# A change to a kernel

A Trainium2 kernel in raw Bass for eight cores. Each change is traced through the code before it is run; then its result is given, and at the end why.

## The inputs

From the reference program:

~~~python
kernel_name = 'mk_seq_preln_d1_jaxref_2048_bbcdf7'
def setup_inputs(seed: int = 0):
    np.random.seed(seed)
    _w = jnp.asarray
    def _L0_attn_setup():
        import jax, jax.numpy as jnp
        import numpy as np
        N_HEAD = 16
        N_KV_HEAD = 4
        HEAD_DIM = 128
        N_EMBD = 2048
        ROPE_BASE = 100000.0
        EPS = 1e-06
        MASK_VAL = -10000.0
        def _rope_tables(t, dtype):
            half = HEAD_DIM // 2
            inv_freq = 1.0 / ROPE_BASE ** (jnp.arange(half, dtype=jnp.float32) / half)
            freqs = jnp.arange(t, dtype=jnp.float32)[:, None] * inv_freq[None, :]
            return (jnp.cos(freqs).astype(dtype), jnp.sin(freqs).astype(dtype))
        def _apply_rope(x, cos, sin):
            x1, x2 = jnp.split(x, 2, axis=-1)
            c = cos[None, :, None, :]
            s = sin[None, :, None, :]
            return jnp.concatenate([x1 * c + x2 * s, -x1 * s + x2 * c], axis=-1)
        def _rms_norm(x):
            return x * jax.lax.rsqrt(jnp.mean(jnp.square(x), axis=-1, keepdims=True) + EPS)
        key = jax.random.key(seed)
        ks = jax.random.split(key, 5)
        b, t = (2, 2048)
        std = 0.02
        return {'x': jax.random.normal(ks[0], (b, t, N_EMBD), dtype=jnp.float32), 'wq': jax.random.normal(ks[1], (N_EMBD, N_HEAD * HEAD_DIM), dtype=jnp.float32) * std, 'wk': jax.random.normal(ks[2], (N_EMBD, N_KV_HEAD * HEAD_DIM), dtype=jnp.float32) * std, 'wv': jax.random.normal(ks[3], (N_EMBD, N_KV_HEAD * HEAD_DIM), dtype=jnp.float32) * std, 'wo': jax.random.normal(ks[4], (N_EMBD, N_EMBD), dtype=jnp.float32) * std}
    _L0_attn_in = _L0_attn_setup()
    def _L0_ffn_setup():
        import jax, jax.numpy as jnp
        import numpy as np
        DIM_IN = 2048
        DIM_HIDDEN = 8192
        key = jax.random.key(seed)
        k_x, k_g, k_u, k_d = jax.random.split(key, 4)
        s_in = 1.0 / np.sqrt(DIM_IN)
        s_hid = 1.0 / np.sqrt(DIM_HIDDEN)
        x = jax.random.normal(k_x, (4, 2048, DIM_IN), dtype=jnp.float32)
        w_gate = jax.random.uniform(k_g, (DIM_HIDDEN, DIM_IN), jnp.float32, -s_in, s_in)
        w_up = jax.random.uniform(k_u, (DIM_HIDDEN, DIM_IN), jnp.float32, -s_in, s_in)
        w_down = jax.random.uniform(k_d, (DIM_IN, DIM_HIDDEN), jnp.float32, -s_hid, s_hid)
        return {'x': x, 'w_gate': w_gate, 'w_up': w_up, 'w_down': w_down}
    _L0_ffn_in = _L0_ffn_setup()
    _d = {
        "L0_attn_x": _L0_attn_in["x"],
        "L0_attn_wq": _L0_attn_in["wq"],
        "L0_attn_wk": _L0_attn_in["wk"],
        "L0_attn_wv": _L0_attn_in["wv"],
        "L0_attn_wo": _L0_attn_in["wo"],
        "L0_ffn_w_gate": _L0_ffn_in["w_gate"],
        "L0_ffn_w_up": _L0_ffn_in["w_up"],
        "L0_ffn_w_down": _L0_ffn_in["w_down"],
    }
    _x0 = _d["L0_attn_x"]
    _d["L0_attn_x"] = jax.random.normal(jax.random.fold_in(jax.random.key(seed), 1), (4, 4096, 2048), dtype=_x0.dtype)
    del _x0
    return _d
~~~

## The kernel

This version passes the check below. Parts that the changes do not touch are left out, as marked.

~~~python
import numpy as np
import ml_dtypes
from contextlib import ExitStack
from collections import namedtuple
import concourse.bass as bass
import concourse.mybir as mybir
from concourse.bass_utils import run_bass_kernel_spmd
F32 = mybir.dt.float32
BF16 = mybir.dt.bfloat16
AF = mybir.ActivationFunctionType
ALU = mybir.AluOpType
BF = ml_dtypes.bfloat16
EPS_LN = 1e-5
EPS_RMS = 1e-6
ROPE_BASE = 100000.0
SCALE = float(np.float32(1.0) / np.sqrt(np.float32(128.0)))
B, T, D, NH, NKV, DH = 4, 4096, 2048, 16, 4, 8192
NS = 4
DK = D // 128
HC = DH // 128
NCORE = 2 * B
RING = 6
LEAD = 3
NPROB = 6
# ... lines 25 to 36 left out
def host_inputs(x, wq, wk, wv, wo, wg, wu, wd):
# ... lines 38 to 54 left out
        "eps": np.tile(np.array([[EPS_LN, EPS_RMS, 1.0] + [0.0] * 5], np.float32), (128, 1)),
# ... lines 56 to 62 left out
    for c in range(NCORE):
# ... lines 64 to 69 left out
        m["xo"] = np.ascontiguousarray(
            xT[:, own_tokens(ct)].reshape(DK, 128, NS, 512).transpose(2, 0, 1, 3))
        co, si = cosT[:, order], sinT[:, order]
        m["cs"] = np.ascontiguousarray(
# ... lines 74 to 86 stand in the diff
Unit = namedtuple("Unit", "u kind g a half bank prev num piece")
# ... lines 88 to 94 stand in the diff
        self.units = []
        self.pieces = []
# ... lines 97 to 100 left out
        self.k_of_pair = {}
        self.k_of_step = {}
        self.make_units()
# ... lines 104 to 119 stand in the diff
            num[s] += 1
            if piece is not None:
                self.piece_end[piece] = u
            return u
        def piece(name, i):
            self.pieces.append((name, i))
            self.piece_end.append(None)
            return len(self.pieces) - 1
# ... lines 128 to 159 stand in the diff
            self.q_unit[1, h] = unit("Q", 1, h, 0, w)
            self.q_pair[0, h] = self.q_pair[1, h] = pair("Q01", 0, h)
        self.window_end = [len(self.units)]
# ... lines 163 to 168 stand in the diff
            for h in range(NH):
                self.q_unit[j + 1, h] = unit("Q", j + 1, h, 0, piece("q", h))
# ... lines 171 to 206 left out
    def add(self, *it):
        self.items.append(it)
    def push(self, due, key, fn):
        self.pending.append((due, key, fn))
    def flush(self):
        again = True
        while again:
            again = False
            for i, (due, key, fn) in enumerate(self.pending):
                if due <= self.t:
                    del self.pending[i]
                    fn()
                    again = True
                    break
# ... lines 221 to 227 left out
    def dma(self, ready, us):
        self.td = max(self.td, ready) + us
        return self.td + 2.0
    def act(self, ready, us):
        self.ta = max(self.ta, ready) + us
        return self.ta
    def dve(self, ready, us):
        self.tv = max(self.tv, ready) + us
        return self.tv
# ... lines 237 to 239 left out
    def load_piece(self):
        w = self.loaded
        self.loaded += 1
        self.add("LW", w)
        self.pool(0, 1.0)
        self.at_piece[w] = self.dma(self.t, 4.8)
    def load_x(self, g):
        def one(dk):
            def fn():
                self.add("LX", g, dk)
                self.pool(0, 1.0)
                self.at_x[g] = self.dma(self.t, 2.4)
            return fn
        for dk in range(DK):
# ... lines 254 to 256 left out
        self.at_v[g] = self.dma(self.t, 19.0)
# ... lines 258 to 278 left out
    def force_pair(self, p):
        for q in range(self.pairs_done, p + 1):
            self.force(("sq", q))
            self.force(("rs", q))
            self.force(("rm", q))
    def unit_ready(self, u):
        un = self.units[u]
# ... lines 286 to 290 left out
        if un.kind == "X":
            r = max(r, self.at_x.get(un.g, 1e9))
            if any(k[:2] == ("lx", un.g) for _, k, _ in self.pending):
# ... lines 294 to 300 stand in the diff
        if un.kind == "O":
            r = max(r, self.at_y.get(un.g, 1e9))
        return r
    def before_unit(self, u):
        un = self.units[u]
# ... lines 306 to 308 left out
        if un.kind in "KQV":
# ... lines 310 to 317 left out
    def after_unit(self, u):
        un = self.units[u]
        t = self.t
        if un.kind == "X":
            if un.half == 0 and un.a == 0:
# ... lines 323 to 333 stand in the diff
                self.force_pair(p - 2)
            self.add("ROPE", u)
            self.free[u] = self.dve(t, 2.0)
            self.add("ADD", u)
            due = self.pool(self.tv, 1.2)
            if un.num % 2:
# ... lines 340 to 345 stand in the diff
                if un.g == 1:
                    for o in range(NOP):
                        self.add("OLD", o)
# ... lines 349 to 354 stand in the diff
            self.add("OST", u)
            if un.num + NOP < NS * DK:
                self.add("OLD", un.num + NOP)
        while self.loaded < len(self.pieces) and self.piece_end[self.loaded - RING] <= u:
            self.load_piece()
        if un.kind == "Q" and un.a == NH - 1 and un.g in (0, 2, 3):
            self.load_x({0: 2, 2: 3, 3: 4}[un.g])
        if un.kind == "O" and un.a == DK - 1 and un.g < 2:
            self.load_v(un.g + 2)
    def group_stats(self, g):
        t0 = self.ta
        if g == 4:
# ... lines 367 to 370 left out
            def one(dk):
                def fn():
                    self.add("LN", dk)
                    self.dve(0, 2.3)
                    if dk == DK - 1:
                        for i in range(2 * NRAW):
                            self.add("FP", i)
                return fn
# ... lines 379 to 385 stand in the diff
        self.at_r[g] = self.act(self.tv, 2.3)
# ... lines 387 to 396 left out
        for dk in range(DK):
            self.push(t0 + gap * dk, ("cn", g, dk), cn(dk))
    def fill(self, nmm, forced):
        done = 0
        while done < nmm and self.pos < self.limit:
            u = self.pos
            un = self.units[u]
            if self.mm == 0:
                if forced:
                    self.before_unit(u)
                r = self.unit_ready(u)
                if r > self.t:
                    if not forced:
                        return done
                    if r < 1e8:
                        self.t = r
                self.before_unit(u)
            lo = self.mm
            hi = DK if un.kind == "C" else min(DK, lo + min(nmm - done, 8))
            if un.kind == "X" and un.a == 1:
                for i in range(self.xsq, min(DK, hi + 2)):
                    self.add("XSQ", u, i)
                    self.act(0, 0.55)
                    self.xsq = i + 1
            self.add("MM", u, lo, hi)
            self.t += (hi - lo) * (0.03 if un.kind == "C" else MMT)
            done += hi - lo
            self.mm = hi
            if hi == DK:
                self.mm = 0
                self.xsq = 0
                self.pos += 1
                self.after_unit(u)
            self.flush()
        return done
# ... lines 432 to 487 left out
    def run(self):
# ... lines 489 to 492 left out
        self.pos = self.mm = self.xsq = 0
        self.loaded = 0
        self.at_piece, self.at_x, self.at_c, self.at_v, self.at_y, self.at_p = {}, {}, {}, {}, {}, {}
# ... lines 496 to 525 stand in the diff
        n0 = len(self.steps)
        ends = [sum(1 for s in self.steps if s.j <= j) for j in range(NS)]
# ... lines 528 to 551 left out
        for dk in range(DK):
# ... lines 553 to 570 left out
def A(t, off, dims):
    return bass.AP(t, off, [list(d) for d in dims])
class Chain:
    def __init__(self, sem):
        self.sem = sem
        self.n = 0
    def mark(self, instr):
        instr.then_inc(self.sem, 1)
        self.n += 1
def build_program():
    plan = Plan()
    units, steps, pairs, batches = plan.units, plan.steps, plan.pairs, plan.batches
    nc = bass.Bass("TRN2", target_bir_lowering=False)
    dram = {}
    for name, shape, dt in [
        ("xg", [NS, DK, 128, 1024], F32), ("xo", [NS, DK, 128, 512], F32),
        ("wq", [NH, 128, 2048], F32), ("wk", [NKV, 128, 2048], F32),
        ("wv", [128, DK * 512], F32), ("wo", [DK, 128, 2048], F32),
# ... lines 589 to 595 stand in the diff
    scr_o1 = nc.dram_tensor("scr_o1", [NS, DK, 128, 512], F32, kind="Internal").ap()
    scr_xn = nc.dram_tensor("scr_xn", [128, DK, 1024], BF16, kind="Internal").ap()
    es = ExitStack()
    def sem(name):
        return es.enter_context(nc.semaphore(name))
    place = [16512]
    def sb(name, ncol, dt=F32, at=None):
        off = place[0] if at is None else at
        t = nc.alloc_sbuf_tensor_at(name, [128, ncol], dt, offset=off)
        if at is None:
# ... lines 606 to 620 stand in the diff
        gated = sb("gated", HC * 1024, BF16, kv_at)
# ... lines 622 to 625 left out
        xb = sb("xb", DK * 1024, BF16, kv_at + 32768)
        qy_at = place[0]
        qy2 = sb("qy2", 2 * 8192, BF16)
        qy = [qy2[:, 0:8192], qy2[:, 8192:16384]]
        ring = [sb(f"ring{i}", 2048, BF16) for i in range(RING)]
        probs = [sb(f"probs{i}", 1024, BF16) for i in range(NPROB)]
        tail_at = place[0]
        t1 = [sb("t1a", 1024), sb("t1b", 1024)]
        t2 = [sb("t2a", 512), sb("t2b", 512)]
        sq = sb("sq", 2048, BF16)
        rinv = sb("rinv", 1024)
        cc = sb("cc", 1024)
        ss = sb("ss", 1024)
        hi = sb("hi", 512, BF16)
        lo = sb("lo", 512, BF16)
        yc = sb("yc", 512)
# ... lines 642 to 645 left out
        cco, sso = op[2], op[3]
        xgs = [xa, xb, xa, xa, xa]
# ... lines 648 to 663 left out
        ps = es.enter_context(nc.psum_tensor("ps", [128, 4096], F32))
        def bank(i, n=1):
            return ps[:, i * 512:(i + n) * 512]
        psY, psR = 4, 5
        d_con = sem("d_con")
# ... lines 669 to 674 stand in the diff
        d_os = [sem(f"d_os{i}") for i in range(NOP)]
# ... lines 676 to 678 left out
        t_un = sem("t_un")
        t_sc = sem("t_sc")
# ... lines 681 to 683 left out
        t_xc = sem("t_xc")
        a_ex = sem("a_ex")
        a_sq = sem("a_sq")
        a_xs = sem("a_xs")
        a_ri = sem("a_ri")
        a_xe = sem("a_xe")
        a_ce = sem("a_ce")
        a_vv = sem("a_vv")
# ... lines 692 to 699 left out
        v_rp = sem("v_rp")
        v_rm = sem("v_rm")
        v_oa = sem("v_oa")
        v_cn = sem("v_cn")
        v_ln = sem("v_ln")
        v_var = sem("v_var")
# ... lines 706 to 715 stand in the diff
        seen = 0
        for un in units:
# ... lines 718 to 748 left out
        def token_sums(e, q):
            blk2 = [[DK * 1024, 128], [8192, 2], [1024, 2], [1, 512]]
            at = 2 * q * 1024
            e.tensor_tensor(A(xt, 4096 + 2 * q * 512, [[12288, 128], [4096, 2], [512, 2], [1, 512]]),
                            A(xa, at, blk2), A(xa, at + 512, blk2), ALU.add)
            one = [[DK * 1024, 128], [1024, 2], [1, 512]]
            v_chain.mark(e.tensor_tensor(A(xt, 2 * q * 512, [[12288, 128], [512, 2], [1, 512]]),
                                         A(xa, at, one), A(xa, at + 8192 + 512, one), ALU.add))
            e.wait_ge(v_ch, v_chain.n)
            mid = A(xa, at + 512, [[DK * 1024, 128], [7680, 2], [1024, 2], [1, 512]])
            e.tensor_tensor(mid, mid, A(xa, at + 8704, [[DK * 1024, 128], [-8704, 2], [1024, 2], [1, 512]]),
                            ALU.subtract).then_inc(v_xt, 1)
        t_p = sem("t_p")
        def own(t, off, width):
            return A(t, off, [[width, 128], [128, 8], [1, 64]])
# ... lines 764 to 774 stand in the diff
                if un.kind == "K":
# ... lines 776 to 784 left out
            xnum = {u: i for i, u in enumerate(xx_units)}
            for it in plan.items:
                if it[0] == "MM":
                    un, first, end = units[it[1]], it[2], it[3]
                    if first == 0:
                        if un.prev is not None:
                            pv = units[un.prev]
                            e.wait_ge(copied[pv.kind], pv.num + 1)
                        if un.piece is not None:
# ... lines 794 to 804 stand in the diff
                            e.wait_ge(a_st, un.g + 1)
                            for m in range(8):
                                lhsT, rhs = part(un, m)
                                mm = e.matmul(ps[:, un.bank * 512 + m:un.bank * 512 + m + 1], lhsT, rhs,
                                              start=True, stop=True)
# ... lines 810 to 838 stand in the diff
                        b0 = (k % 2) * 1024 + c
                        kh = (st.h // 4) * 1024 + m * 128
                        mm = e.matmul(ps[:, b0:b0 + n], kT[g][:, kh:kh + 128],
                                      qy[st.j % 2][:, st.h * 512 + q0:st.h * 512 + q0 + n],
                                      start=True, stop=True)
# ... lines 844 to 851 stand in the diff
                    for i in range(2):
                        s = (p % 2) * 1024 + i * 512
                        mm = e.matmul(ps[:, (k % 2) * 1024 + i * 512:(k % 2) * 1024 + i * 512 + 512],
                                      ones, sq[:, s:s + 512], start=True, stop=True)
                    mm.then_inc(t_sc, 1)
                elif it[0] == "PV":
# ... lines 858 to 860 left out
                    else:
                        e.wait_ge(a_ex, plan.k_of_step[st.n] + 1)
                    if st.first:
# ... lines 864 to 869 stand in the diff
                        mm = e.matmul(ps[:, psY * 512 + q0:psY * 512 + q0 + n],
# ... lines 871 to 873 left out
                    mm.then_inc(t_pv, 1)
                elif it[0] == "SUM":
# ... lines 876 to 881 stand in the diff
                            lhs, pr[:, c:c + n], start=start, stop=stop)
                    if bt[0].masked:
# ... lines 884 to 889 left out
                        for i, (qd, pr, (_, c, q0, n, _m)) in enumerate(parts):
                            mm = quarter(qd, ones32, pr, c, q0, n,
# ... lines 892 to 905 left out
        def attention_scalar(e):
            ch = a_chain
            e.wait_ge(d_con, 32)
            nxs = 0
            for it in plan.items:
                if it[0] == "EXP":
# ... lines 912 to 915 left out
                    e.activation(probs[st.n % NPROB][:, 0:st.ncol],
                                 ps[:, (k % 2) * 1024:(k % 2) * 1024 + st.ncol],
                                 AF.Exp, scale=SCALE).then_inc(a_ex, 1)
                elif it[0] == "SQ":
                    p = it[1]
                    e.wait_ge(p_ad, 2 * p + 2)
# ... lines 922 to 928 stand in the diff
                    k, p = it[1], it[2]
                    e.wait_ge(t_sc, k + 1)
                    if p:
                        e.wait_ge(v_rm, p)
                    e.activation(rinv[:, :], ps[:, (k % 2) * 1024:(k % 2) * 1024 + 1024], AF.Ln,
                                 bias=eps_rms, scale=1.0 / 128.0).then_inc(a_ex, 1)
                    e.wait_ge(a_ex, k + 1)
                    e.activation(rinv[:, :], rinv[:, :], AF.Exp, scale=-0.5).then_inc(a_ri, 1)
                elif it[0] == "XSQ":
# ... lines 938 to 948 stand in the diff
                            for q in range(4):
                                e.wait_ge(d_x[un.g][q], 64 * x_turn[un.g])
                            e.wait_ge(t_un, xx_units[i - 1] + 1)
                            if all_pairs_before[un.u]:
                                e.wait_ge(t_sc, plan.k_of_pair[all_pairs_before[un.u] - 1] + 1)
                        if dk >= 4:
                            e.wait_ge(t_xc, 15 * i + dk - 3)
                        s = dk % 4
                    off = dk * 1024 + un.half * 512
# ... lines 958 to 972 stand in the diff
                    e.activation(rcol[:, un.g * 8:un.g * 8 + 8], bank(un.bank)[:, 0:8],
                                 AF.Copy).then_inc(a_ce, 1)
                elif it[0] == "RST":
# ... lines 976 to 978 left out
                    e.wait_ge(a_sl, ch.n)
                    e.activation(t1[1][:, :], t1[1][:, :], AF.Exp, scale=-0.5).then_inc(a_st, 1)
# ... lines 981 to 997 left out
        def attention_vector(e):
# ... lines 999 to 1001 left out
            for it in plan.items:
# ... lines 1003 to 1030 left out
                elif it[0] == "ROPE":
                    un = units[it[1]]
                    p, half = un.num // 2, un.num % 2
                    ta, tb = t1[p % 2], t2[half]
# ... lines 1035 to 1038 left out
                    elif un.g == 0:
                        c0, s0 = cco[:, :], sso[:, :]
                    else:
# ... lines 1042 to 1047 stand in the diff
                        e.wait_ge(p_ad, un.num - 1)
                    b0 = un.bank * 512
# ... lines 1050 to 1065 left out
                elif it[0] == "RM":
# ... lines 1067 to 1074 left out
                    elif pa.kind == "Q01":
                        e.wait_ge(t_un, plan.group_end["V", 1] + 1)
                        dst = A(qy2, pa.a * 512, [[2 * 8192, 128], [8192, 2], [1, 512]])
                        src = A(t1[pa.p % 2], 0, [[1024, 128], [512, 2], [1, 512]])
                        mul = A(rinv, 0, [[1024, 128], [512, 2], [1, 512]])
                    else:
                        e.wait_ge(t_un, plan.group_end["V", pa.g] + 1)
                        dst = qy[pa.g % 2][:, pa.a * 512:pa.a * 512 + 1024]
                        src, mul = t1[pa.p % 2][:, :], rinv[:, :]
                    tt(dst, src, mul, ALU.mult).then_inc(v_rm, 1)
                elif it[0] == "OADD":
                    un = units[it[1]]
                    i = un.num % NOP
                    e.wait_ge(t_un, un.u + 1)
                    e.wait_ge(d_ol[i], 16 * (un.num // NOP + 1))
# ... lines 1090 to 1099 stand in the diff
                    if g:
                        e.wait_ge(v_rm, all_pairs_before[xx_units[2 * g]])
                    ch.mark(tt(rinv[:, :], t1[0][:, :], t1[0][:, :], ALU.mult))
                    e.wait_ge(v_ch, ch.n)
                    tt(t1[1][:, :], t1[1][:, :], rinv[:, :], ALU.subtract).then_inc(v_var, 1)
                elif it[0] == "TAB":
                    g = it[1]
# ... lines 1107 to 1122 stand in the diff
                        e.wait_ge(a_st, 5)
# ... lines 1124 to 1127 left out
                    e.wait_ge(v_ch, ch.n)
                    tt(x, rinv[:, :], t1[1][:, :], ALU.mult).then_inc(v_ln, 1)
# ... lines 1130 to 1136 left out
        def attention_gpsimd(e):
            for it in plan.items:
                if it[0] == "LX":
# ... lines 1140 to 1142 left out
                    if g == 3 and dk == 0:
                        e.wait_ge(t_un, plan.q_unit[2, NH - 1] + 1)
                    if g == 4:
                        if dk == 0:
                            e.wait_ge(t_un, plan.q_unit[3, NH - 1] + 1)
                            for i in range(NOP):
                                e.wait_ge(d_os[i], 16 * (2 * DK // NOP))
                        src = A(scr_o1.tensor, dk * 128 * 512,
                                [[512, 128], [DK * 128 * 512, 2], [1, 512]])
# ... lines 1152 to 1159 stand in the diff
                    if w >= RING:
                        e.wait_ge(t_un, plan.piece_end[w - RING] + 1)
                    src = dram["wk"] if name == "k" else dram["wq"] if name == "q" else dram["wo"]
                    e.dma_start(out=ring[w % RING][:, :], in_=src[i, :, :]).then_inc(d_w[w % RING], 16)
                elif it[0] == "LV":
                    g = it[1]
                    if g:
                        e.wait_ge(t_un, plan.group_end["O", g - 2] + 1)
# ... lines 1168 to 1181 left out
        def attention_sync(e):
            e.dma_start(out=cb[:, :], in_=dram["cb"][:, :]).then_inc(d_con, 16)
            e.dma_start(out=eps[:, :], in_=dram["eps"][:, :]).then_inc(d_con, 16)
            for it in plan.items:
                if it[0] == "CS":
                    g = it[1]
# ... lines 1188 to 1193 stand in the diff
                    o = it[1]
                    i = o % NOP
                    if o < NOP:
                        e.wait_ge(v_rp, plan.rope_before[2])
                    else:
                        e.wait_ge(d_os[i], 16 * (o // NOP))
                    e.dma_start(out=op[i][:, :], in_=dram["xo"][o // DK, o % DK, :, :]).then_inc(d_ol[i], 16)
# ... lines 1201 to 1603 left out
~~~

## The check

Each version is built for the chip and then run in the instruction-level simulator with its race detector on. The run must end, and the outputs must be finite and agree with the reference within bounds. A version can fail by a data race, a semaphore race, a deadlock, NaN or inf, wrong values, a read of memory that it has not written, or a refusal by the build. The simulator fills memory that was never written with NaN and refuses most reads of bytes that still belong to an earlier tile.

## Change 1, to the kernel above

~~~diff
--- before.py
+++ after.py
@@ -74,13 +74,14 @@
             np.concatenate([co, co], 0).reshape(128, NS, 1024).transpose(1, 0, 2))
         m["sn"] = np.ascontiguousarray(
             np.concatenate([-si, si], 0).reshape(128, NS, 1024).transpose(1, 0, 2))
-        cb = np.zeros((128, 384), BF)
+        cb = np.zeros((128, 512), BF)
         cb[:, 0:128] = 1.0
         cb[0:128:32, 128:256] = 1.0
         p = np.arange(64)[:, None]
         q = np.arange(64)[None, :]
         cb[0:64, 256:320] = (p <= q)
         cb[64:128, 256:320] = (p < q) if ct == 0 else (p <= q)
+        cb[:, 384:512] = 1.0 / D
         m["cb"] = cb
         maps.append(m)
     return maps
@@ -88,7 +89,7 @@
 Step = namedtuple("Step", "n j h hd tiles ncol masked first final batch mnum")
 Pair = namedtuple("Pair", "p kind g a")
 MMT = 0.2157
-COPY_SEM = {"X": "xe", "C": "ce", "K": "rp", "Q": "rp", "V": "vv", "O": "oa"}
+COPY_SEM = {"A": "cw", "X": "xe", "C": "ce", "K": "rp", "Q": "rp", "V": "vv", "O": "oa"}
 class Plan:
     def __init__(self):
         self.items = []
@@ -104,16 +105,20 @@
         self.make_steps()
         self.run()
     def make_units(self):
-        num = {"xe": 0, "ce": 0, "rp": 0, "vv": 0, "oa": 0}
+        num = {"cw": 0, "xe": 0, "ce": 0, "rp": 0, "vv": 0, "oa": 0}
         at_bank = {}
         self.group_end = {}
+        self.turn = 0
         self.q_unit = {}
         self.q_pair = {}
         self.k_pair = {}
+        self.c_unit = {}
+        self.v_unit = {}
         def unit(kind, g, a, half, piece=None, bank=None):
             u = len(self.units)
             if bank is None:
-                bank = 6 + u % 2
+                bank = 6 + self.turn % 2
+                self.turn += 1
             s = COPY_SEM[kind]
             self.units.append(Unit(u, kind, g, a, half, bank, at_bank.get(bank), num[s], piece))
             at_bank[bank] = u
@@ -128,32 +133,49 @@
         def pair(kind, g, a):
             self.pairs.append(Pair(len(self.pairs), kind, g, a))
             return len(self.pairs) - 1
-        def stats(g):
-            for half in range(2):
-                unit("X", g, 0, half)
-                unit("X", g, 1, half)
-            if g < NS:
-                unit("C", g, 0, 0)
+        def stats(g, banks=(None,) * 4):
+            for i in range(4):
+                unit("X", g, i % 2, i // 2, None, banks[i])
+        def column(g, bank=None):
+            self.c_unit[g] = unit("C", g, 0, 0, None, bank)
+        def key(g, h, pc, banks=(None, None)):
+            unit("K", g, h, 0, pc, banks[0])
+            unit("K", g, h, 1, pc, banks[1])
+            self.k_pair[g] = pair("K", g, h)
         def keys(g, pcs):
             for h in range(NKV):
-                unit("K", g, h, 0, pcs[h])
-                unit("K", g, h, 1, pcs[h])
-                self.k_pair[g] = pair("K", g, h)
+                key(g, h, pcs[h])
+        def value(g, m, bank=None):
+            self.group_end["V", g] = self.v_unit[g, m] = unit("V", g, m, 0, None, bank)
         def values(g):
             for m in range(8):
-                self.group_end["V", g] = unit("V", g, m, 0)
+                value(g, m)
         def wo(j, lo=0, hi=DK):
             for dt in range(lo, hi):
                 self.group_end["O", j] = unit("O", j, dt, 0, piece("o", dt))
-        for i, b in enumerate((6, 7, 0, 1)):
-            unit("X", 0, i % 2, i // 2, None, b)
-        unit("C", 0, 0, 0)
         kp = [piece("k", h) for h in range(NKV)]
-        keys(0, kp)
-        values(0)
-        stats(1)
-        keys(1, kp)
-        values(1)
+        self.a_unit = [unit("A", 0, 0, 0, kp[0], 4), unit("A", 0, 1, 0, kp[1], 2)]
+        stats(0, (6, 7, 0, 1))
+        key(0, 0, kp[0], (4, 5))
+        key(0, 1, kp[1], (2, 3))
+        self.a_unit += [unit("A", 0, 2, 0, kp[2], 6), unit("A", 0, 3, 0, kp[3], 7)]
+        column(0, 0)
+        key(0, 2, kp[2], (6, 7))
+        self.a_unit.append(unit("A", 0, 4, 0, None, 1))
+        for m in range(4):
+            value(0, m, 4 + m % 2)
+        key(0, 3, kp[3], (6, 7))
+        for m in range(4, 8):
+            value(0, m, 4 + m % 2)
+        stats(1, (6, 7, 4, 5))
+        key(1, 0, kp[0], (6, 7))
+        column(1, 4)
+        key(1, 1, kp[1], (5, 4))
+        key(1, 2, kp[2], (6, 7))
+        key(1, 3, kp[3], (5, 4))
+        for m in range(8):
+            value(1, m, (6, 7, 5, 4)[m % 4])
+        self.last_in = dict(at_bank)
         for h in range(NH):
             w = piece("q", h)
             self.q_unit[0, h] = unit("Q", 0, h, 0, w)
@@ -163,6 +185,7 @@
         for j in (1, 2):
             wo(j - 1, 0, STAT_AT)
             stats(j + 1)
+            column(j + 1)
             wo(j - 1, STAT_AT, DK)
             keys(j + 1, [piece("k", h) for h in range(NKV)])
             values(j + 1)
@@ -294,7 +317,7 @@
                 r = 1e9
         if un.kind == "C":
             r = max(r, self.at_r.get(un.g, 1e9))
-        if un.kind in "KQV":
+        if un.kind in "KQV" and (un.g > 1 or un.kind == "Q"):
             r = max(r, self.at_c.get(un.g, 1e9))
         if un.kind == "V":
             r = max(r, self.at_v.get(un.g, 1e9))
@@ -323,11 +346,22 @@
                 self.force_pair(self.pairs_seen - 1)
             self.add("XE", u)
             self.free[u] = self.act(t, 0.7)
-            if un.a == 1 and un.half == 1:
+            if un.a == 1 and un.half == 1 and un.g > 1:
                 self.group_stats(un.g)
         elif un.kind == "C":
             self.add("CE", u)
             self.free[u] = self.act(t, 0.3)
+        elif un.kind == "A":
+            if un.a < NKV:
+                self.add("CW", u)
+                self.free[u] = self.dve(t, 2.3)
+            else:
+                self.add("AE", u)
+                self.free[u] = self.act(t, 0.7)
+                self.at_v[0] = self.at_v[1] = t + 3.0
+                for q in range(4):
+                    self.add("CV", q)
+                    self.dve(self.free[u], 2.3)
         elif un.kind in "KQ":
             p = un.num // 2
             if un.num % 2 == 0 and p >= 2:
@@ -340,6 +374,8 @@
                 self.pairs_seen = p + 1
                 self.pair_chain(p, due)
             if un.kind == "K" and un.g == 0 and un.a == NKV - 1 and un.half == 1:
+                self.add("TQ")
+                self.dve(0, 1.4)
                 self.add("CS", 1)
             if un.kind == "Q" and un.a == NH - 1 and un.g in (1, 2):
                 self.add("CS", un.g + 1)
@@ -349,6 +385,9 @@
         elif un.kind == "V":
             self.add("VEV", u)
             self.free[u] = self.act(t, 0.7)
+            if un.g < 2:
+                self.add("CN", un.g, un.a)
+                self.at_c[un.g] = self.dve(t, 1.2)
         elif un.kind == "O":
             self.add("OADD", u)
             self.free[u] = self.dve(t, 0.8)
@@ -379,7 +418,7 @@
             for dk in range(DK):
                 self.push(tr + 4.0 * dk, ("ln", dk), one(dk))
             return
-        gap = 1.1 if g < 2 else 2.0
+        gap = 2.0
         self.add("VAR", g)
         self.dve(t0, 2.3)
         self.add("RST", g)
@@ -496,30 +535,84 @@
         self.at_r = {}
         self.free = {}
         self.pairs_done = self.pairs_seen = 0
-        self.add("CS", 0)
+        def one(u):
+            self.add("MM", u, 0, DK)
+            self.t = max(self.t, self.at_piece.get(self.units[u].piece, 0.0)) + 1.0
+        def group(us, k, dk, us_first):
+            for u in us:
+                self.add("MM", u, dk, dk + 1)
+            for u in us_first:
+                self.add("MM", u, dk, dk + 1)
+            self.t = max(self.t, k) + MMT * (len(us) + len(us_first))
+        for _ in range(2):
+            self.load_piece()
+        at = []
         for dk in range(DK):
             self.add("LX", 0, dk)
-            self.at_x[0] = self.dma(0, 2.4)
-        for _ in range(4):
+            at.append(self.dma(0, 1.75))
+        self.add("CS", 0)
+        for _ in range(2):
             self.load_piece()
         self.load_v(0)
-        self.at_v[1] = self.at_v[0]
+        self.at_v = {}
+        at_v = self.td + 2.0
         for dk in range(DK):
             self.add("LX", 1, dk)
-            self.at_x[1] = self.dma(0, 2.4)
+            self.at_x[1] = self.dma(0, 1.75)
         for _ in range(2):
             self.load_piece()
+        for u in self.a_unit[:2]:
+            one(u)
+            self.after_unit(u)
+        x0 = self.a_unit[1] + 1
         for dk in range(DK):
-            self.add("XSQ", 1, dk)
-            self.add("XSQ", 3, dk)
-            for u in range(4):
-                self.add("MM", u, dk, dk + 1)
-        self.t = self.at_x[0] + 1.0
-        self.pos = 4
-        for u in range(4):
+            self.add("XSQ", x0 + 1, dk)
+            self.add("XSQ", x0 + 3, dk)
+            group(range(x0, x0 + 4), at[dk], dk, range(x0 + 4, x0 + 8))
+        self.ta = max(self.ta, self.t)
+        for u in range(x0, x0 + 4):
             self.after_unit(u)
-        self.pos = 4
+        self.add("VAR", 0)
+        self.dve(self.ta, 2.3)
+        self.add("RST", 0)
+        self.act(self.tv, 2.3)
+        for u in self.a_unit[2:4]:
+            one(u)
+            self.after_unit(u)
+        self.add("TAB", 0)
+        self.dve(self.ta, 2.6)
+        self.add("MM", self.c_unit[0], 0, DK)
+        self.after_unit(self.c_unit[0])
+        h2 = self.c_unit[0] + 1
+        for u in (h2, h2 + 1):
+            self.add("MM", u, 0, DK)
+            self.t += DK * MMT
+        self.add("MM", h2 + 2, 0, DK)
+        self.t = max(self.t, at_v) + DK * MMT
+        for u in (x0 + 4, x0 + 5, h2 + 2, x0 + 6, x0 + 7, h2, h2 + 1):
+            self.after_unit(u)
         self.limit = self.window_end[0]
+        self.pos = h2 + 3
+        x1 = self.v_unit[0, 7] + 1
+        while self.pos < x1:
+            self.fill(8, True)
+        self.force_pair(self.pairs_seen - 1)
+        for dk in range(DK):
+            self.add("XSQ", x1 + 1, dk)
+            self.add("XSD", dk)
+            group(range(x1, x1 + 4), self.at_x[1], dk, ())
+            self.flush()
+        self.ta = max(self.ta, self.t)
+        self.tv = max(self.tv, self.t)
+        for u in range(x1, x1 + 4):
+            self.after_unit(u)
+        self.add("VAR", 1)
+        self.dve(self.ta, 2.3)
+        self.add("RST", 1)
+        self.at_r[1] = self.act(self.tv, 2.3)
+        self.add("TAB", 1)
+        self.dve(self.at_r[1], 2.6)
+        self.pos = x1 + 4
         while self.pos <= self.q_unit[1, LEAD]:
             self.fill(8, True)
         window = -1
@@ -589,7 +682,7 @@
         ("wg", [HC, 128, 2048], F32), ("wu", [HC, 128, 2048], F32),
         ("wd", [DK * 4, 128, 2048], F32),
         ("cs", [NS, 128, 1024], F32), ("sn", [NS, 128, 1024], F32),
-        ("cb", [128, 384], BF16), ("eps", [128, 8], F32),
+        ("cb", [128, 512], BF16), ("eps", [128, 8], F32),
     ]:
         dram[name] = nc.dram_tensor(name, shape, dt, kind="ExternalInput").ap()
     out = nc.dram_tensor("outT", [2, DK, 128, 1024], F32, kind="ExternalOutput").ap()
@@ -606,15 +699,16 @@
             place[0] += ncol * (4 if dt == F32 else 2)
         return t
     with es:
-        cb = sb("cb_s", 384, BF16)
+        cb = sb("cb_s", 512, BF16)
         eps = sb("eps_s", 8)
         rcol = sb("rcol", 32)
-        place[0] = 16512 + 1024
+        place[0] = 16512 + 1280
         ones = cb[:, 0:128]
         selm = cb[:, 128:256]
         mask = cb[:, 256:320]
         zero32 = cb[:, 320:352]
         ones32 = cb[:, 0:32]
+        avg = cb[:, 384:512]
         eps_ln, eps_rms = eps[:, 0:1], eps[:, 1:2]
         xa = sb("xa", DK * 1024, BF16)
         kv_at = place[0]
@@ -669,6 +763,12 @@
         d_w = [sem(f"d_w{i}") for i in range(RING)]
         d_xa = [sem(f"d_xa{i}") for i in range(4)]
         d_xb = [sem(f"d_xb{i}") for i in range(4)]
+        d_x0 = [sem(f"d_x0{i}") for i in range(DK)]
+        v_cw = sem("v_cw")
+        v_cv = sem("v_cv")
+        a_av = sem("a_av")
+        v_xs = sem("v_xs")
+        v_tq = sem("v_tq")
         d_cs = sem("d_cs")
         d_v = sem("d_v")
         d_ol = [sem(f"d_ol{i}") for i in range(NOP)]
@@ -706,10 +806,12 @@
         v_tb = sem("v_tb")
         v_ch = sem("v_ch")
         p_ad = sem("p_ad")
-        copied = {"X": a_xe, "C": a_ce, "K": v_rp, "Q": v_rp, "V": a_vv, "O": v_oa}
+        copied = {"A": v_cw, "X": a_xe, "C": a_ce, "K": v_rp, "Q": v_rp, "V": a_vv, "O": v_oa}
         a_chain, v_chain = Chain(a_sl), Chain(v_ch)
         k_pair, q_pair = plan.k_pair, plan.q_pair
-        x_turn = {0: 1, 1: 1, 2: 2, 3: 3, 4: 4}
+        def centred(g):
+            return 8 * (g + 1) if g < 2 else 16 + DK * (g - 1)
+        x_turn = {1: 1, 2: 1, 3: 2, 4: 3}
         d_x = [d_xa, d_xb, d_xa, d_xa, d_xa]
         xx_units = [un.u for un in units if un.kind == "X" and un.a == 1]
         all_pairs_before = {}
@@ -764,11 +866,15 @@
         def attention_tensor(e):
             def part(un, dk):
                 x = xgs[un.g] if un.kind in "XKQV" else None
+                if un.kind == "A":
+                    if un.a < NKV:
+                        return avg, ring[un.piece % RING][:, dk * 128:dk * 128 + 128]
+                    return avg, qy[1][:, dk * 512:dk * 512 + 512]
                 wt = None if un.piece is None else ring[un.piece % RING]
                 if un.kind == "X":
                     if un.a == 0:
                         return ones, x[:, dk * 1024 + un.half * 512:dk * 1024 + un.half * 512 + 512]
-                    s = dk % 4 if un.g else 2 * (dk % 2) + un.half
+                    s = dk % 4 if un.g > 1 else 2 * (dk % 2) + un.half
                     return ones, sq[:, s * 512:s * 512 + 512]
                 if un.kind == "C":
                     return t1[1][0:1, dk * 128:dk * 128 + 128], eps[0:1, 2:3]
@@ -794,11 +900,15 @@
                             e.wait_ge(d_w[un.piece % RING], 16 * (un.piece // RING + 1))
                         if un.u == 0:
                             e.wait_ge(d_con, 32)
+                        if un.kind == "A" and un.a == NKV:
+                            e.wait_ge(d_v, 16)
+                        if un.kind == "K" and un.g < 2:
+                            e.wait_ge(v_cw, un.a + 1)
                         if un.kind == "X" and un.g:
                             for i in range(4):
                                 e.wait_ge(d_x[un.g][i], 64 * x_turn[un.g])
-                        if un.kind in "KQV" and un.g > 0:
-                            e.wait_ge(v_cn, DK * (un.g + 1))
+                        if un.kind == "Q" or un.kind in "KV" and un.g > 1:
+                            e.wait_ge(v_cn, centred(un.g))
                         if un.kind == "V":
                             e.wait_ge(d_v, 16 * max(1, un.g))
                         if un.kind == "C":
@@ -810,29 +920,33 @@
                             mm.then_inc(t_un, 1)
                             continue
                     for dk in range(first, end):
-                        if un.kind == "X" and un.g == 0 and dk % 4 == 0 and un.a == 0:
-                            e.wait_ge(d_x[0][dk // 4], 64)
+                        if un.kind == "X" and un.g == 0 and un.a == 0:
+                            e.wait_ge(d_x0[dk], 16)
                         if un.kind == "X" and un.a == 1:
                             if un.g == 0:
                                 e.wait_ge(a_xs, 2 * dk + un.half + 1)
+                            elif un.g == 1 and un.half == 1:
+                                e.wait_ge(v_xs, dk + 1)
+                            elif un.g == 1:
+                                e.wait_ge(a_xs, 2 * DK + dk + 1)
                             else:
-                                e.wait_ge(a_xs, DK * xnum[un.u] + dk + 1)
-                        if un.kind == "K" and un.g == 0 and un.a == 0 and un.half == 0:
-                            e.wait_ge(v_cn, dk + 1)
+                                e.wait_ge(a_xs, DK * (xnum[un.u] - 1) + dk + 1)
+                        if un.kind == "V" and un.g == 0 and un.a == 0 and dk % 4 == 0:
+                            e.wait_ge(v_cv, dk // 4 + 1)
                         if un.kind == "O":
                             e.wait_ge(v_ym, NH * un.g + dk + 1)
                         lhsT, rhs = part(un, dk)
-                        mm = e.matmul(bank(un.bank), lhsT, rhs, start=dk == 0, stop=dk == DK - 1)
+                        dst = bank(un.bank)
+                        if un.kind == "A" and un.a < NKV:
+                            dst = dst[:, 0:128]
+                        mm = e.matmul(dst, lhsT, rhs, start=dk == 0, stop=dk == DK - 1)
                         if dk == DK - 1:
                             mm.then_inc(t_un, 1)
                         elif un.kind == "X" and un.a == 1:
                             mm.then_inc(t_xc, 1)
                 elif it[0] == "S":
                     st, k = steps[it[1]], it[2]
-                    if k < 2:
-                        e.wait_ge(a_xe, 4)
-                    else:
-                        e.wait_ge(a_ex, k - 1)
+                    e.wait_ge(a_ex, k - 1)
                     if st.first:
                         e.wait_ge(v_rm, max(q_pair[st.j, st.h], k_pair[st.j]) + 1)
                     for (g, m), c, q0, n, _ in st.tiles:
@@ -844,8 +958,12 @@
                     mm.then_inc(t_sc, 1)
                 elif it[0] == "RS":
                     k, p = it[1], it[2]
-                    if k < 2:
+                    if k == 0:
                         e.wait_ge(a_xe, 4)
+                        e.wait_ge(a_ce, 1)
+                        e.wait_ge(a_av, 1)
+                    elif k == 1:
+                        e.wait_ge(v_rp, 4)
                     else:
                         e.wait_ge(a_ex, k - 1)
                     e.wait_ge(a_sq, p + 1)
@@ -864,6 +982,9 @@
                         e.wait_ge(a_vv, 8 * (st.j + 1))
                         if st.hd:
                             e.wait_ge(v_yc, st.hd)
+                        else:
+                            last = units[plan.last_in[psY]]
+                            e.wait_ge(copied[last.kind], last.num + 1)
                     pr = probs[st.n % NPROB]
                     nt = len(st.tiles)
                     for i, ((g, m), c, q0, n, _) in enumerate(st.tiles):
@@ -876,6 +997,9 @@
                     bt = [steps[n] for n in batches[it[1]]]
                     if bt[0].first and bt[0].hd:
                         e.wait_ge(a_rl, bt[0].hd)
+                    elif bt[0].first:
+                        last = units[plan.last_in[psR]]
+                        e.wait_ge(copied[last.kind], last.num + 1)
                     def quarter(qd, lhs, pr, c, q0, n, start, stop):
                         return e.matmul(
                             ps[32 * qd:32 * qd + 32, psR * 512 + q0:psR * 512 + q0 + n],
@@ -922,7 +1046,7 @@
                     if p >= 2:
                         e.wait_ge(t_sc, plan.k_of_pair[p - 2] + 1)
                     if nxs:
-                        e.wait_ge(t_un, xx_units[nxs - 1] + 1)
+                        e.wait_ge(t_un, nxs)
                     e.activation(sq[:, (p % 2) * 1024:(p % 2) * 1024 + 1024], t1[p % 2][:, :],
                                  AF.Square).then_inc(a_sq, 1)
                 elif it[0] == "RLN":
@@ -938,11 +1062,19 @@
                     un, dk = units[it[1]], it[2]
                     x = xgs[un.g]
                     if un.g == 0:
-                        if un.half == 0 and dk % 4 == 0:
-                            e.wait_ge(d_x[0][dk // 4], 64)
+                        if un.half == 0:
+                            e.wait_ge(d_x0[dk], 16)
                         if dk >= 2:
                             e.wait_ge(t_xc, 2 * (dk - 2) + un.half + 1)
                         s = 2 * (dk % 2) + un.half
+                    elif un.g == 1:
+                        if dk == 0:
+                            for q in range(4):
+                                e.wait_ge(d_xb[q], 64)
+                            e.wait_ge(t_sc, plan.k_of_pair[all_pairs_before[un.u] - 1] + 1)
+                        if dk >= 2:
+                            e.wait_ge(t_xc, 2 * (DK - 1) + 2 * (dk - 2) + 1)
+                        s = 2 * (dk % 2)
                     else:
                         i = xx_units.index(un.u)
                         if dk == 0:
@@ -958,15 +1090,23 @@
                     e.activation(sq[:, s * 512:s * 512 + 512], x[:, off:off + 512],
                                  AF.Square).then_inc(a_xs, 1)
                     if dk == DK - 1:
-                        nxs += 1
+                        nxs = (xx_units[3] if un.g == 1 else un.u) + 1
                 elif it[0] == "XE":
                     un = units[it[1]]
                     e.wait_ge(t_un, un.u + 1)
                     if un.a == 0 and un.half == 0:
                         if all_pairs_before[un.u]:
                             e.wait_ge(v_rm, all_pairs_before[un.u])
+                    if un.a == 0 and un.g < 2:
+                        e.activation(A(op[un.g], un.half * 256, [[512, 128], [64, 4], [1, 64]]),
+                                     A(ps, un.bank * 512, [[4096, 128], [128, 4], [1, 64]]),
+                                     AF.Copy, scale=1.0 / D)
                     e.activation(t1[un.a][:, un.half * 512:un.half * 512 + 512], bank(un.bank),
                                  AF.Copy, scale=1.0 / D).then_inc(a_xe, 1)
+                elif it[0] == "AE":
+                    un = units[it[1]]
+                    e.wait_ge(t_un, un.u + 1)
+                    e.activation(yc[:, :], bank(un.bank), AF.Copy).then_inc(a_av, 1)
                 elif it[0] == "CE":
                     un = units[it[1]]
                     e.wait_ge(t_un, un.u + 1)
@@ -1042,6 +1182,10 @@
                         c0, s0 = own(cc, 0, 1024), own(ss, 0, 1024)
                     e.wait_ge(t_un, un.u + 1)
                     e.wait_ge(v_tb, un.g + 1)
+                    if un.kind == "Q" and un.g == 0:
+                        e.wait_ge(v_tq, 1)
+                    if un.kind == "K" and un.a == 1 and un.half == 0:
+                        e.wait_ge(t_un, plan.c_unit[un.g] + 1)
                     if half == 0 and p >= 2:
                         e.wait_ge(v_rm, p - 1)
                     if un.num >= 2:
@@ -1090,10 +1234,39 @@
                     tt(op[i][:, :], bank(un.bank), op[i][:, :], ALU.add).then_inc(v_oa, 1)
                 elif it[0] == "CN":
                     g, dk = it[1], it[2]
+                    if g < 2:
+                        e.wait_ge(t_un, plan.v_unit[g, dk] + 1)
+                        x = A(xgs[g], dk * 128, [[DK * 1024, 128], [1024, DK], [1, 64]])
+                        tt(x, x, A(op[g], dk * 64, [[512, 128], [0, DK], [1, 64]]),
+                           ALU.subtract).then_inc(v_cn, 1)
+                    else:
+                        if dk == 0:
+                            e.wait_ge(a_xe, 4 * (g + 1))
+                        x = xgs[g][:, dk * 1024:dk * 1024 + 1024]
+                        tt(x, x, t1[0][:, :], ALU.subtract).then_inc(v_cn, 1)
+                elif it[0] == "CW":
+                    un = units[it[1]]
+                    e.wait_ge(t_un, un.u + 1)
+                    w = ring[un.piece % RING]
+                    cols = A(w, 0, [[2048, 128], [128, DK], [1, 128]])
+                    tt(cols, cols, A(ps, un.bank * 512, [[4096, 128], [0, DK], [1, 128]]),
+                       ALU.subtract).then_inc(v_cw, 1)
+                elif it[0] == "CV":
+                    q = it[1]
+                    e.wait_ge(a_av, 1)
+                    w = A(qy2, 8192 + q * 2048, [[2 * 8192, 128], [512, 4], [1, 512]])
+                    tt(w, w, A(yc, 0, [[512, 128], [0, 4], [1, 512]]), ALU.subtract).then_inc(v_cv, 1)
+                elif it[0] == "XSD":
+                    dk = it[1]
                     if dk == 0:
-                        e.wait_ge(a_xe, 4 * (g + 1))
-                    x = xgs[g][:, dk * 1024:dk * 1024 + 1024]
-                    tt(x, x, t1[0][:, :], ALU.subtract).then_inc(v_cn, 1)
+                        for q in range(4):
+                            e.wait_ge(d_xb[q], 64)
+                        e.wait_ge(t_sc, plan.k_of_pair[all_pairs_before[xx_units[3]] - 1] + 1)
+                    if dk >= 2:
+                        e.wait_ge(t_xc, 2 * (DK - 1) + 2 * (dk - 2) + 2)
+                    x = xb[:, dk * 1024 + 512:dk * 1024 + 1024]
+                    q = 2 * (dk % 2) + 1
+                    tt(sq[:, q * 512:q * 512 + 512], x, x, ALU.mult).then_inc(v_xs, 1)
                 elif it[0] == "VAR":
                     g = it[1]
                     e.wait_ge(a_xe, 4 * (g + 1))
@@ -1107,16 +1280,13 @@
                     e.wait_ge(a_st, g + 1)
                     e.wait_ge(d_cs, 32 * (g + 1))
                     r = t1[1][:, :]
-                    if g == 0:
-                        ch.mark(tt(cc[:, :], cc[:, :], r, ALU.mult))
-                        ch.mark(tt(ss[:, :], ss[:, :], r, ALU.mult))
-                        e.wait_ge(v_ch, ch.n)
-                        d8 = [[512, 128], [64, 8], [1, 64]]
-                        e.tensor_copy(A(cco, 0, d8), own(cc, 0, 1024))
-                        e.tensor_copy(A(sso, 0, d8), own(ss, 0, 1024)).then_inc(v_tb, 1)
-                    else:
-                        tt(cc[:, :], cc[:, :], r, ALU.mult)
-                        tt(ss[:, :], ss[:, :], r, ALU.mult).then_inc(v_tb, 1)
+                    tt(cc[:, :], cc[:, :], r, ALU.mult)
+                    tt(ss[:, :], ss[:, :], r, ALU.mult).then_inc(v_tb, 1)
+                elif it[0] == "TQ":
+                    e.wait_ge(v_tb, 1)
+                    d8 = [[512, 128], [64, 8], [1, 64]]
+                    e.tensor_copy(A(cco, 0, d8), own(cc, 0, 1024))
+                    e.tensor_copy(A(sso, 0, d8), own(ss, 0, 1024)).then_inc(v_tq, 1)
                 elif it[0] == "LN":
                     dk = it[1]
                     if dk == 0:
@@ -1152,8 +1322,9 @@
                         dst = A(xa, dk * 1024, [[DK * 1024, 128], [512, 2], [1, 512]])
                         e.dma_start(out=dst, in_=src).then_inc(d_x[g][dk // 4], 16)
                     else:
+                        done = d_x[g][dk // 4] if g else d_x0[dk]
                         e.dma_start(out=xgs[g][:, dk * 1024:dk * 1024 + 1024],
-                                    in_=dram["xg"][g, dk, :, :]).then_inc(d_x[g][dk // 4], 16)
+                                    in_=dram["xg"][g, dk, :, :]).then_inc(done, 16)
                 elif it[0] == "LW":
                     w = it[1]
                     name, i = plan.pieces[w]
@@ -1188,6 +1359,9 @@
                     if g:
                         e.wait_ge(v_rp, plan.rope_before[g])
                         e.wait_ge(v_tb, g)
+                        e.wait_ge(v_tq, 1)
+                    else:
+                        e.wait_ge(d_x0[7], 16)
                     e.dma_start(out=cc[:, :], in_=dram["cs"][g, :, :]).then_inc(d_cs, 16)
                     e.dma_start(out=ss[:, :], in_=dram["sn"][g, :, :]).then_inc(d_cs, 16)
                 elif it[0] == "OLD":
~~~

### Trace

1. The hunks in order.
 - `cb` widens to 512 columns, with `avg` = 1/D in columns 384:512.
 - `COPY_SEM` and `copied` gain kind "A" with `v_cw`.
 - `make_units` gives explicit banks to windows 0 and 1, and places key 3 of group 0 between V 3 and V 4.
 - `after_unit` adds CW, AE, CV, TQ, and CN per V unit for g<2.
 - `run` is a new prologue.
 - The `cb` tensors and the base place[0] change (1024 to 1280).
 - New semaphores are `d_x0`, `v_cw`, `v_cv`, `a_av`, `v_xs`, `v_tq`; `centred` and `x_turn` change.
 - The PE gets new waits on MM, RS, S, PV, SUM.
 - ACT changes SQ, XSQ, XE and adds AE.
 - Vector changes ROPE, CN, TAB and adds CW, CV, XSD, TQ.
 - GpSimd LX signals `d_x0[dk]` for g=0; sync CS gets new waits.

2. Space at the base. `cb_s` is 512*2 = 1024 bytes, `eps_s` 32, `rcol` 128: 1184, under the 1280 reserved. Total growth is 256 bytes per partition.

3. Unit numbers. A0=0 (bank 4), A1=1 (bank 2), X=2..5 (banks 6,7,0,1), K(0,0)=6,7 (4,5), K(0,1)=8,9 (2,3), A2=10 (6), A3=11 (7), C0=12 (0), K(0,2)=13,14 (6,7), A4=15 (1), V 0..3 = 16..19 (4,5,4,5), K(0,3)=20,21 (6,7), V 4..7 = 22..25, X of g=1 = 26..29, K(1,0)=30,31, C1=32, K(1,1)=33,34, and so on to V(1,7)=46. Does `t_un` rise in unit order? PE issue is A0, A1, then per dk X 2..5 followed by K 6..9. At dk=15 the increments come in order 2..9. Next come 10, 11, 12, 13, 14, 15, then `self.pos = h2 + 3` = 16. X of g=1 ends in order 26..29 and `pos` becomes 30. The Trainium skill's tensor-engine page states that matmuls start and complete in program order, so `t_un` >= u+1 means that unit u is done.

4. Weight centring. A0 puts `avg`^T w summed over 16 slices into bank 4 columns 0:128: the mean over D, equal on all partitions. CW waits `t_un` 1, subtracts with a zero-step broadcast over DK, and increments `v_cw`. It has one PSUM and one SBUF input, which is legal for VectorE. K(0,0) waits `v_cw` >= 1, K(0,3) >= 4; A numbers 0..3 match the CW order. For wv, A4 waits `d_v` 16, AE copies bank 1 into `yc` and raises `a_av`, CV q rewrites `qy[1]` quarter q, and V 0 waits `v_cv` >= dk//4+1: 1,2,3,4. Written before read; it holds.

5. `t_xc` over the g=0 and g=1 rounds. In g=0 units 3 and 5 each add 15, total 30. XSQ dk=2 half 0 waits 1, dk=15 half 1 waits 2*13+2 = 28. In g=1, XSQ dk=2 waits 30+1, XSD dk=2 waits 30+2, XSD dk=15 waits 30+28. Slots: ACT writes 0 and 2, vector 1 and 3, and `part` reads 2*(dk%2)+half. The a_xs wait for g=1 half 0 is 32+dk+1, with 32 from g=0. For g=2 the first index is i=4: 16*3+dk+1 = 49, and 32+16 = 48 came before. This matches. SQ's `nxs` is 6 after g=0 and 30 after g=1, covering units 5 and 29.

6. Chain banks. RS k=0 writes banks 0,1: `a_xe` 4 covers X 4,5, `a_ce` 1 covers C0, `a_av` 1 covers A4. RS k=1 writes banks 2,3: `v_rp` 4 covers K(0,1). First PV and SUM in banks 4 and 5 wait on the last copy through `last_in`. Each reuse is covered.

7. Tables and `t1`. ROPE of K(0,1) writes `t1[1]` with p=1, half 0, after `t_un` >= c_unit+1 = 13, so C0 has read the row; its wait `v_tb` >= 1 puts it after TAB 0. TQ raises `v_tq`, and Q ROPE and CS g>0 wait for it.

8. Centring of x for g<2. CN waits only `t_un >= v_unit[g, dk] + 1`, then writes `x = A(xgs[g], dk * 128, [[DK * 1024, 128], [1024, DK], [1, 64]])` in place: tokens 128m..128m+63 of every dk slice. Operand `op[g]` was filled by XE for both halves, and `a_xe` precedes this through VAR on the vector queue. Which later readers of the raw x exist? In g=1 all K units (30..38) precede V 39..46, V m reads only block m, and CN m waits for V m. That group closes.

9. Group 0 is different: K(0,3), units 20 and 21, comes after V 0..3 (16..19). Unit 20 reads the first 512 tokens of each dk slice of `xa`, blocks 0..3. CN(0,0)..CN(0,3) wait `t_un` 17, 18, 19, 20 and write within exactly those tokens. `t_un` reaches 20 when V 3 ends, which is when the PE goes on to unit 20. Nothing on the CN side waits for `t_un` 21 or 22.

10. Does unit 20 wait for CN? Its waits are: previous in bank 6 is unit 13 (num 4), so `v_rp` >= 5; `d_w` for its piece; `v_cw` >= 4. The v_cn line reads `if un.kind == "Q" or un.kind in "KV" and un.g > 1`, which skips K of g=0. The old code had K(0,0) wait `v_cn` >= dk+1 per slice; the new code removes that block. `v_rp` 5 comes from ROPE 13, emitted by the `after_unit` loop before any V unit, so it precedes CN(0,0) in the vector queue and says nothing of CN(0,0..3). The per-dk waits name only X, V and O.

11. Could an RS placed between order them? An RS waits `a_sq` and `a_ex`; these could carry an earlier vector instruction through `v_rm`. To cover CN(0,3), an RM emitted after it would have to be consumed by an RLN and an RS ahead of unit 20's first matmul, all between two consecutive units. Nothing printed builds that: `after_unit` for V adds only VEV and CN, and the K unit's own `force_pair` comes after its matmuls. Part of `before_unit` is left out, but no printed line makes such a chain.

12. Values. Centred weights cancel a constant per token, so either version of x gives nearly the same K, and a value comparison would likely not notice. The access itself stays unordered: DVE writes `xa` columns 384..447 of each slice while PE reads columns 0..511.

13. Weighing. Bank reuse, counts and sources hold wherever printed. The fault is the in-place CN of group 0 against K(0,3), with neither side waiting for the other. It is met in the first window on the ordinary schedule, and the race detector is expected to report it on `xa`. The forecast is a data race.

Verdict before the run: it fails with a data race (chance of passing: 13 in 100).

### Result

The version failed with a data race.

~~~text
RaceCondition: Single-core race (core 0)
READ(xa_46) without proper synchronization with prior op WRITE(xa_46) which is DVE instruction #32, but this READ is only synchronized with DVE instructions through #28.
Prior Instruction I-28684 : DVE TensorTensor out=[dt.bfloat16@xa_46_set:[[16384, 128], [1024, 16], [1, 64]]] in=[dt.bfloat16@xa_46_set:[[16384, 128], [1024, 16], [1, 64]], dt.float32@op0_82_set:[[512, 128], [0, 16], [1, 64]]] op=AluOpType.subtract  update:S[v_cn]++1
Current Instruction I-533 :  PE Matmult out=[dt.float32@ps_set+3072:[[4096, 128], [1, 512]]] in=[dt.bfloat16@xa_46_set:[[16384, 128], [1, 512]], dt.bfloat16@ring3_61_set:[[2048, 128], [1, 128]]] start_tensor_calc=True stop_tensor_calc=False tile_size=(128, 128) tile_position=(0, 0) 
~~~

## Trying a fix

Steps 9 and 10 found this. The PE read of `xa` with `ring3` into `ps_set+3072`, bank 6, is the dk 0 matmul of unit 20; DVE #32, with `op0` and `v_cn`, is a group 0 CN. Unit 20 must wait for CN(0,3), which precedes it in the plan.

~~~diff
--- before.py
+++ after.py
@@ -905,4 +905,6 @@
                         if un.kind == "K" and un.g < 2:
                             e.wait_ge(v_cw, un.a + 1)
+                        if un.kind == "K" and un.g == 0 and un.a == NKV - 1:
+                            e.wait_ge(v_cn, 4)
                         if un.kind == "X" and un.g:
                             for i in range(4):
~~~

CN(0,0) to CN(0,3) raise `v_cn` to 4, so unit 20 reads its first 512 tokens after all four writes. CN(0,4) waits for `t_un` 23, past unit 21. The new wait points back: CN(0,3) needs only `t_un` 20 and is emitted before unit 20, so no cycle arises. Centred weights make the half-centred tokens harmless. What remains is a second fault behind the first, in the many new waits or the left-out lines. Chance of passing: 80 in 100.

The patched version passed the check.

The run confirms that the wait for `v_cn` 4 removes the reported race and builds no deadlock in the simulator; the patched version was not run on a chip. It cures the fault and keeps the new unit order. It gives up any overlap of unit 20 with CN(0,0) to CN(0,3). "CN(0,3) needs only `t_un` 20" is too narrow: the vector work queued before it must also be done.

## Why change 1 failed

A matmul that reads columns which another engine rewrites in place needs an order with that write, whichever of the two goes first. The change puts K(0,3) after V 0..3, whose ends release the writes, and `if un.kind == "Q" or un.kind in "KV" and un.g > 1` asks K of group 0 for no `v_cn`. In the passing kernel K(0,0)'s `v_cn` wait, `dk + 1`, made every K read of group 0 follow the centring.

The Trainium skill's overview calls unsynchronised concurrent access a real hazard. On a chip CN(0,3) can run beside unit 20's matmuls, so one token may be centred in some slices only, and the centred weights then no longer cancel its mean. The size of that error was not run.

The trace in hindsight. The forecast was right. Steps 9 and 10 decided it, and the recount of their units, waits and columns agrees. Two details of step 1 are false, and neither touches the verdict. S gains no wait: it only loses its `a_xe` branch for `k < 2`. The explicit banks go to groups 0 and 1, which both lie in the first window.

Step 11 rested partly on the left-out part of `before_unit` and argued only for CN(0,3). The reported write is CN(0,0), three V units earlier, and the message settles that no ordering chain covered it. Step 12's view that values would hardly move speaks of wholly old or wholly new `xa`; a mixture over slices was not run. Step 13 named no second fault, and the patched version passed with the one wait added.

To carry over. When a change drops a wait on an in-place update, or moves a reader or the update past the other, list every instruction that reads those bytes, and check for each that it is ordered after the update or the update after it, by a wait or by a chain of waits, explicit drains and queue order. An algebraic identity that makes old and new data equivalent does not replace that order.
